# A change to a kernel

A Trainium2 kernel in raw Bass. Each change is traced through the code before it is run; then its result is given, and at the end why.

## The inputs

The reference program's inputs, by name, type and shape:

~~~text
x: float32 [8, 100, 512]
ctx_1024: float32 [8, 722, 512]
mask_BxS2_bk0: bool [8, 722]
L0_ffn_gate: float32 [512, 16]
L0_ffn_W1: float32 [16, 512, 1024]
L0_ffn_b1: float32 [16, 1024]
L0_ffn_W2: float32 [16, 1024, 512]
L0_ffn_b2: float32 [16, 512]
L1_xattn_ln_x_g: float32 [512]
L1_xattn_ln_x_b: float32 [512]
L1_xattn_ln_l_g: float32 [512]
L1_xattn_ln_l_b: float32 [512]
L1_xattn_q_gamma: float32 [64]
L1_xattn_k_gamma: float32 [64]
L1_xattn_W_q: float32 [512, 512]
L1_xattn_W_kv: float32 [512, 1024]
L1_xattn_W_out: float32 [512, 512]
L1_xattn_b_out: float32 [512]
L1_ffn_Wg: float32 [4, 512]
L1_ffn_bg: float32 [4]
L1_ffn_Wi: float32 [2048, 512]
L1_ffn_Wo: float32 [512, 2048]
L1_ffn_A: float32 [4, 4, 512]
L1_ffn_B: float32 [4, 2048, 4]
~~~

## The kernel

This version passes the check below. Parts that the changes do not touch are left out, as marked.

~~~python
import numpy as np
import concourse.bass as bass
from concourse import mybir
from contextlib import ExitStack
FP32 = mybir.dt.float32
BF16 = mybir.dt.bfloat16
FP16 = mybir.dt.float16
I32 = mybir.dt.int32
U32 = mybir.dt.uint32
ALU = mybir.AluOpType
ACT = mybir.ActivationFunctionType
AX = mybir.AxisListType.X
B, S, D = 8, 100, 512
C = 722
P = 128
KD = D // P
# ... lines 17 to 32 left out
XT = B * S
Q = P // 2
DQ = D // 2
# ... lines 36 to 43 left out
def allocator(nc, ctx):
# ... lines 45 to 49 left out
    def sb(name, shape, dt=FP32):
        return ctx.enter_context(nc.sbuf_tensor(name, shape, dt))
    def pb(name, shape):
# ... lines 53 to 55 left out
        bank = ctx.enter_context(nc.psum_tensor(name, [P, 512], FP32))[0:shape[0], 0:n]
        return bank if len(shape) == 2 else bank.rearrange("p (a b) -> p a b", b=shape[2])
    def sem(name):
        used.append(nc.alloc_semaphore(name))
        return used[-1]
# ... lines 61 to 67 left out
def keep_awake(pe, bank, square, n):
    for i in range(n):
        pe.matmul(bank[:, 0:P], square[:, :], square[:, :], start=True, stop=True)
def distances(nc, io, res):
    ctx = ExitStack()
    with ctx:
        sb, pb, sem = allocator(nc, ctx)
        x_sb, ident = res["x"], res["ident"]
        ones = res["ones"]
        xl = res["Wmem"][0:S, 0:B * D].rearrange("p (b d) -> p b d", d=D)
# ... lines 78 to 82 left out
        lens = res["Wmem"][0:S, B * D:B * D + B * S].rearrange("p (b s) -> p b s", s=S)
# ... lines 84 to 144 left out
        def _(sp):
            for g in range(B // 2):
                sp.dma_start(x_sb[:, 2 * g:2 * g + 2, :], io["x"][2 * g:2 * g + 2].rearrange("b s d -> s b d")).then_inc(x_in[g], 16)
# ... lines 148 to 196 left out
        def _(dve):
            link = make_linker(dve, res["dve_chain"])
            dve.memset(d2[:, :, :, :], 0.0).then_inc(zf, 1)
            for g in range(B // 2):
                bs = slice(2 * g, 2 * g + 2)
                dve.wait_ge(x_in[g], 16)
                layernorm_stats(link, dve, x_sb[:, bs, :], stats[:, bs, :], mv[:, bs, :], 2)
# ... lines 204 to 206 left out
                for b in (2 * g, 2 * g + 1):
                    dve.tensor_scalar(xl[:, b, :], x_sb[:, b, :], mv[:, b, 0:1], rstd[:, b:b + 1],
# ... lines 209 to 234 left out
            link(dve.scalar_tensor_tensor(length[:, :], mv[:, :, 1], float(D), length[:, :], ALU.mult, ALU.mult))
# ... lines 236 to 346 left out
def warp(nc, io, res):
    ctx = ExitStack()
    with ctx:
        sb, pb, sem = allocator(nc, ctx)
        ctx_rows, fill, ident = res["ctx_rows"], res["fill"], res["ident"]
# ... lines 352 to 371 left out
        gap_whole, blend_whole = [pb(f"gap{j}", [P, D]) for j in range(2)], [pb(f"blend{j}", [P, D]) for j in range(2)]
# ... lines 373 to 375 left out
        pidx_bank, pfil_bank = [pb(f"pidx{i}", [P, D]) for i in range(2)], [pb(f"pfil{i}", [P, D]) for i in range(2)]
        pidx, pfil = [bank[:, 0:2] for bank in pidx_bank], [bank[:, 0:KC] for bank in pfil_bank]
        whole = res["Wmem"]
        kept = whole[:, 0:B * D].rearrange("p (b d) -> p b d", d=D)
# ... lines 380 to 484 left out
        def read_index(act, b):
            act.wait_ge(idx_mm, b + 1)
            act.copy(idxf[:, b:b + 1], pidx[b % 2][:, 0:1])
            act.copy(t128[:, b:b + 1], pidx[b % 2][:, 1:2])
            act.copy(fill[:, b, :], pfil[b % 2][0:S, :]).then_inc(idx_rd, 1)
# ... lines 490 to 515 left out
        def scales(pool):
            pool.wait_ge(summed, B)
            pool.tensor_scalar(mean[:, :], total[:, :], -1.0 / D, None, ALU.mult).then_inc(mean_ok, 1)
            pool.wait_ge(squared0, B)
            pool.tensor_scalar(square[:, :], square[:, :], 1.0 / D, EPS, ALU.mult, ALU.add).then_inc(var_ok, 1)
# ... lines 521 to 542 left out
        def products(pe, n, parts):
# ... lines 544 to 551 left out
            for i in parts:
                bank, c, k = (kbank, vbank)[i // KD][u], i // KD * D, i % KD
                ins = pe.matmul(bank[:, :], lnT[u][:, k, :], Wkv[:, k, c:c + D], start=k == 0, stop=k == KD - 1)
            if parts[-1] == 2 * KD - 1:
                ins.then_inc(kv_mm, 1)
        def keep_keys(act, n):
# ... lines 558 to 560 left out
            act.copy(keys[n % 2], kbank[n % 2][:, :]).then_inc(k_ok, 1)
        def keep_values(act, n):
            if n >= 2:
                act.wait_ge(v_out[n % 2], 16 * (n // 2))
            act.copy(vals[n % 2], vbank[n % 2][:, :]).then_inc(v_ok, 1)
# ... lines 566 to 607 left out
        def keep_keys_T(act, n):
# ... lines 609 to 611 left out
            act.copy(keysT[n % 2], turned_n[:, :]).then_inc(keyT_ok, 1)
# ... lines 613 to 640 left out
        def keep_path(act, i):
            q0, q1 = copies[i]
            act.wait_ge(scanned_r, ST - q0)
            act.copy(path[:, :, q0:q1].rearrange("p a s -> p s a"), walk[:, q0:q1, NC - 2:0:-2]).then_inc(path_ok, 1)
# ... lines 645 to 790 left out
        ins = dve.bn_stats(stats[:, i, :], src[:, i, :])
    link(ins)
    for i in range(n):
        ins = dve.bn_aggr(mv[:, i, :], stats[:, i, :])
# ... lines 795 to 806 left out
def route(nc, io, res):
    ctx = ExitStack()
    with ctx:
        sb, pb, sem = allocator(nc, ctx)
        x_sb, ctx_rows, ident, ones = res["x"], res["ctx_rows"], res["ident"], res["ones"]
        NPF = 2
        pathb = res["pathb"]
        pathf = res["cost_mem"][:, B * D:B * D + NPF * CT * S].rearrange("p (t s) -> p t s", s=S)
        gate_w = sb("gate_w", [P, KD, E_N])
        xn = res["cost_mem"][0:S, 0:B * D].rearrange("p (b d) -> p b d", d=D)
# ... lines 817 to 827 left out
        before, all_rows = sb("before", [S, S], BF16), sb("all_rows", [S, S], BF16)
# ... lines 829 to 849 left out
        px_whole = [pb(f"px{i}", [P, D]) for i in range(2)]
# ... lines 851 to 863 left out
        def _(sp):
# ... lines 865 to 873 left out
            for b in range(B):
                sp.wait_ge(xn_ok, b + 1)
                sp.dma_start(res["sum_d"][b * S:(b + 1) * S, :], x_sb[:, b, :]).then_inc(kept_rows, 16)
# ... lines 877 to 879 left out
        def _(pool):
# ... lines 881 to 902 left out
            for i, to in enumerate((res["xg_sb"][:, 0, 0:DQ], res["xg_sb"][:, 1, 0:DQ], res["xg_sb"][:, 0, DQ:D])):
# ... lines 904 to 964 left out
        def _(act):
# ... lines 966 to 987 left out
            act.copy(kept_same, same)
            act.wait_ge(in_ok, TOPK)
            act.copy(kept_tile, in_tile)
        @block.vector
        def _(dve):
# ... lines 993 to 1020 left out
            for b in range(B):
# ... lines 1022 to 1025 left out
                dve.tensor_tensor(x_sb[:, b, :], x_sb[:, b, :], px[b % 2][:, :], ALU.add).then_inc(x_ok, 1)
# ... lines 1027 to 1029 left out
                link(dve.bn_stats(stats[:, b, :], x_sb[:, b, :]))
# ... lines 1031 to 1034 left out
                dve.tensor_scalar(xn[:, b, :], x_sb[:, b, :], mv[:, b, 0:1], rstd[:, b:b + 1], ALU.subtract, ALU.mult).then_inc(xn_ok, 1)
# ... lines 1036 to 1088 left out
def expert_parts(io, res, sb, sem, bank):
    x_sb, ident = res["x"], res["ident"]
    W1 = [res["W_first"], res["shared"][:, 0:KD * H].rearrange("p (k h) -> p k h", h=H)]
    W2 = [res["W_second"], res["shared"][:, KD * H:2 * KD * H].rearrange("p (j d) -> p j d", d=D)]
    HH, JH = H // 2, HJ // 2
# ... lines 1094 to 1097 left out
    raw, y_last, y_more = pieces[:, 2, 0:DQ], pieces[:, 2, DQ:D], pieces[:, 3, 0:DQ]
    b2 = [pieces[:, 4, u * DQ:(u + 1) * DQ] for u in range(2)]
    xT = pieces[:, 5, 0:KD * Q].rearrange("p (k s) -> p k s", s=Q)
    first_rows, rows, ahead = xg[:, 0, 0:DQ], xg[:, 1, 0:DQ], xg[:, 0, DQ:D]
    from_row, to_more, to_last = (sb(n, [P, 1], I32) for n in ("from_row", "to_more", "to_last"))
    pa = [bank[0][:, 0:DQ], bank[1][:, 0:DQ]]
    pt, px, py = bank[2:4], bank[4][:, 0:DQ], bank[5][:, 0:DQ]
    turned = [(i, n, half, (2 * i + n) + JH * half) for i in range(2) for n in range(2) for half in range(2)]
# ... lines 1106 to 1114 left out
    pgate = bank[6][:, 0:3 * CHUNKS]
# ... lines 1116 to 1125 left out
    def expert_sp(sp):
# ... lines 1127 to 1140 left out
        sp.dma_start(res["bout"][:, :], io["bout"].rearrange("(o d) -> o d", o=1).broadcast_to([S, D])).then_inc(res["vec_in"], 16)
# ... lines 1142 to 1157 left out
        for b in range(B):
            sp.dma_start(x_sb[:, b, :], res["sum_d"][b * S:(b + 1) * S, :]).then_inc(x_back[b], 16)
    def expert_pe(pe):
# ... lines 1161 to 1179 left out
        def second_layer(c, w):
            pe.wait_ge(py_rd, c)
            for i, n, half, j in turned:
# ... lines 1183 to 1237 left out
    def expert_act(act):
        def keep_rows(c):
            act.wait_ge(xt_mm, c + 2)
            act.wait_ge(a_mm[1], c + 1)
            act.copy(xT.rearrange("p (h m) s -> p m h s", h=2), px.rearrange("p (m h s) -> p m h s", m=2, h=2)).then_inc(xt_ok, 1)
        def pass_on(c):
            act.wait_ge(xg_in[2], 16 * c + 16)
            act.copy(rows, ahead).then_inc(rows_ok, 1)
            act.copy(from_row[:, :], res["gidx"][:, bass.ds(c + 3, 1)]).then_inc(from_ok, 1)
        act.wait_ge(xt_mm, 1)
        act.copy(xT.rearrange("p (h m) s -> p m h s", h=2), px.rearrange("p (m h s) -> p m h s", m=2, h=2)).then_inc(xt_ok, 1)
        act.wait_ge(a_mm[0], 1)
        act.copy(pre[:, 0:DQ], pa[0]).then_inc(a_rd[0], 1)
# ... lines 1251 to 1253 left out
        with act.Fori(0, E_N - 1, 2) as e:
            for u in range(2):
                c0, c1 = chunks_of(act, e + u)
                with act.Fori(c0 + 1, c1 + 1) as c:
                    act.wait_ge(t_mm, 2 * c - 1)
                    for i, n, half, j in turned[0:JH]:
# ... lines 1260 to 1263 left out
                    act.copy(pre[:, 0:DQ], pa[0]).then_inc(a_rd[0], 1)
                    keep_rows(c)
                    pass_on(c)
    def expert_dve(dve):
        def keep_second(c):
            dve.wait_ge(a_mm[1], c + 1)
            dve.tensor_copy(pre[:, DQ:D], pa[1]).then_inc(a_rd[1], 1)
        def hidden(c, e):
            dve.wait_ge(t_mm, 2 * c)
            for i, n, half, j in turned[JH:]:
# ... lines 1274 to 1339 left out
def attend(nc, io, res):
    ctx = ExitStack()
    with ctx:
        sb, pb, sem = allocator(nc, ctx)
        x_sb, ident, lat, att = res["x"], res["ident"], res["lat"], res["att"]
# ... lines 1345 to 1362 left out
        vc = part(B * D).rearrange("p (b d) -> p b d", d=D)
# ... lines 1364 to 1368 left out
        bank = [pb(f"ba{i}", [P, D]) for i in range(8)]
        turn_b, val_b, qk_b, sum_b = bank[0:2], bank[2:4], bank[4:7], bank[7]
        bs = [bank[4 + i][0:S, 0:NK] for i in range(4)]
        bp = [bank[i][:, 0:4 * S].rearrange("p (t s) -> p t s", s=S) for i in range(2)]
        bo = bank[2:4]
# ... lines 1374 to 1386 left out
        last_out, expert_sp, expert_pe, expert_act, expert_pool, expert_dve = expert_parts(io, res, sb, sem, bank)
        full_sp, full_pe, full_act, full_pool, full_dve = full_batches(io, res, sb, sem, bank, qT[:, :, :].rearrange("p k n -> p (k n)"))
# ... lines 1389 to 1414 left out
        def _(pool):
# ... lines 1416 to 1435 left out
            for b in range(B):
                pool.wait_ge(lat_ok, b + 1)
                pool.tensor_tensor(x_sb[:, b, :], x_sb[:, b, :], bout[:, :], ALU.add).then_inc(xb_ok, 1)
# ... lines 1439 to 1444 left out
        def _(pe):
# ... lines 1446 to 1452 left out
            def value_rows(b):
# ... lines 1454 to 1458 left out
                for k in range(KD):
                    ins = pe.matmul(val_b[b % 2][0:S, :], lnT[:, k, b * S:(b + 1) * S], Wkv[:, k, D:2 * D], start=k == 0, stop=k == KD - 1)
# ... lines 1461 to 1533 left out
            def turn_x(b, i):
# ... lines 1535 to 1537 left out
                for k in range(KD):
                    ins = pe.transpose(bank[i][:, k * P:k * P + S], xn[:, b % 2, k * P:(k + 1) * P], ident[0:S, 0:S])
                ins.then_inc(x_mm, 1)
            def logits(b, i):
# ... lines 1542 to 1546 left out
                for k in range(KD):
                    ins = pe.matmul(bank[i][0:S, 0:E_L + ER], xT[:, k, b * S:(b + 1) * S], res["WgA"][:, k, :], start=k == 0, stop=k == KD - 1)
                ins.then_inc(l_mm, 1)
            def low_T():
# ... lines 1551 to 1553 left out
                for b in range(HB):
                    ins = pe.transpose(bank[0][:, b * S:(b + 1) * S], res["low"][:, b, :], ident[0:S, 0:S])
                ins.then_inc(lt_mm, 1)
            def spread_weights(k):
# ... lines 1558 to 1563 left out
                pe.matmul(bank[1 - k][:, 0:NH2], res["ones"][0:S, :], res["wdiag"][k].rearrange("p b s -> p (b s)"), start=True, stop=True).then_inc(wb_mm, 1)
# ... lines 1565 to 1620 left out
        def _(act):
# ... lines 1622 to 1661 left out
            def keep_x(b, i):
                act.wait_ge(x_mm, b + 1)
                act.wait_ge(v_mm, B)
                act.activation(xT[:, :, b * S:(b + 1) * S], bank[i][:, :].rearrange("p (k s) -> p k s", k=KD)[:, :, 0:S],
# ... lines 1666 to 1695 left out
            for p in range(PAIRS + PB):
# ... lines 1697 to 1701 left out
                if p == TAIL + 1:
                    act.wait_ge(lt_mm, 1)
                    act.activation(lowT[:, 0:NH2], bank[0][:, 0:NH2], ACT.Copy).then_inc(lt_ok, 1)
                if p == TAIL + 2:
                    act.wait_ge(wb_mm, 2)
                    act.activation(wb[1][:, 0:NH2], bank[0][:, 0:NH2], ACT.Copy).then_inc(wb_ok[1], 1)
# ... lines 1708 to 1717 left out
        def _(dve):
            link = make_linker(dve, res["dve_chain"])
            def variances(m):
                for b in (2 * m, 2 * m + 1):
                    dve.wait_ge(x_back[b], 16)
                    ins = dve.bn_stats(stats[:, b, :], x_sb[:, b, :])
# ... lines 1724 to 1728 left out
            def normalise(m):
                dve.wait_ge(root_ok, m + 1)
                link(dve.reciprocal(rstd[:, 2 * m:2 * m + 2], rstd[:, 2 * m:2 * m + 2]))
                for b in (2 * m, 2 * m + 1):
                    dve.tensor_scalar(lat[:, b, :], x_sb[:, b, :], mv[:, b, 0:1], rstd[:, b:b + 1], ALU.subtract, ALU.mult).then_inc(lat_ok, 1)
# ... lines 1734 to 1776 left out
            def add_x(b):
                dve.wait_ge(w_mm, b + 1)
                dve.wait_ge(xb_ok, b + 1)
                dve.scalar_tensor_tensor(x_sb[:, b, :], bo[b % 2][0:S, :], few[0:S, b:b + 1], x_sb[:, b, :], ALU.mult, ALU.add).then_inc(out_ok, 1)
            def moments(b):
                dve.wait_ge(out_ok, b + 1)
                link(dve.bn_stats(res["stats_f"][:, b, :], x_sb[:, b, :]))
                dve.bn_aggr(res["mv_f"][:, b, :], res["stats_f"][:, b, :]).then_inc(mv_ok, 1)
            def norm_x(b):
# ... lines 1786 to 1789 left out
                dve.tensor_scalar(xn[:, b % 2, :], x_sb[:, b, :], res["mv_f"][:, b, 0:1], res["rs"][:, b:b + 1], ALU.subtract, ALU.mult).then_inc(xn_ok, 1)
            def keep_logits(b, i):
# ... lines 1792 to 1794 left out
                dve.tensor_tensor(res["lga"][:, b, :], bank[i][0:S, 0:E_L + ER], res["bgx"], ALU.add).then_inc(lg_ok, 1)
            for i in range(4):
                lowest(i)
            for p in range(PAIRS + PB):
# ... lines 1799 to 1827 left out
                if p == TAIL + 1:
                    dve.wait_ge(wb_mm, 1)
                    dve.tensor_copy(wb[0][:, 0:NH2], bank[1][:, 0:NH2]).then_inc(wb_ok[0], 1)
            keep_logits(NORMED - 1, 0)
def full_batches(io, res, sb, sem, bank, spare_cols):
# ... lines 1833 to 1837 left out
    ident, x_sb = res["ident"], res["x"]
# ... lines 1839 to 1849 left out
    q, o = part(D)[0:S, :], part(D)[0:S, :]
# ... lines 1851 to 1857 left out
    bt, b0, b1, p0, p1, bo = bank[0:6]
# ... lines 1859 to 1880 left out
    def full_pe(pe):
        def body(b, r):
# ... lines 1883 to 1890 left out
            def turned(dst, src, rr):
# ... lines 1892 to 1902 left out
            for t in range(NT):
                turn(turned(bt, rows[0:KR[t], t, :], KR[t]))
            for t in range(NT):
                for w in (Wkv[:, :, 0:D], Wkv[:, :, D:2 * D]):
                    turn(times(b0[0:KR[t], :], lambda k: lnT[:, k, cols[t]:cols[t] + KR[t]], w))
            turn(times(b0[0:S, :], lambda k: lnT[:, k, C:NKD], Wq))
            for t in range(NT):
                turn(turned(bt, rows[0:KR[t], t, :], KR[t]))
            turn(turned(bt, q[:, :], S))
# ... lines 1912 to 1928 left out
            turn(turned(bt, o[:, :], S))
# ... lines 1930 to 1953 left out
    def full_dve(dve):
# ... lines 1955 to 1959 left out
        def body(b, r):
# ... lines 1961 to 1975 left out
            dve.tensor_copy(rows[0:S, CT, :], x_sb[:, bass.ds(b, 1), :].rearrange("p o d -> p (o d)"))
# ... lines 1977 to 2003 left out
            def unit(x, rr):
                xh = x.rearrange("p (h d) -> p h d", d=DH)
                dve.tensor_tensor(sc[0:S, 0:D] if rr == S else prT[0:rr, 0:6, :].rearrange("p t s -> p (t s)")[:, 0:D], x, x, ALU.mult)
                sq = (sc[0:S, 0:D] if rr == S else prT[0:rr, 0:6, :].rearrange("p t s -> p (t s)")[:, 0:D]).rearrange("p (h d) -> p h d", d=DH)
# ... lines 2008 to 2034 left out
            for h in range(HEADS):
                take()
                for i, bank in enumerate((b0, b1)):
                    dve.tensor_tensor_reduce(out=sc[:, i * HALF:(i + 1) * HALF], in0=bank[0:S, 0:HALF], in1=bias[:, i * HALF:(i + 1) * HALF],
# ... lines 2039 to 2060 left out
            dve.tensor_tensor(x_sb[:, bass.ds(b, 1), :].rearrange("p o d -> p (o d)"), x_sb[:, bass.ds(b, 1), :].rearrange("p o d -> p (o d)"), b0[0:S, :], ALU.add)
# ... lines 2062 to 2066 left out
F, E_L, R_L = 2048, 4, 4
FJ = F // P
# ... lines 2069 to 2081 left out
    res["topi"] = part(B * 8)[0:S, :].bitcast(U32).rearrange("p (b c) -> p b c", b=B)
    res["topf"] = part(B * 8)[0:S, :].rearrange("p (b c) -> p b c", b=B)
    res["hot"] = [part(B * E_L)[0:S, :].rearrange("p (b e) -> p b e", b=B) for k in range(2)]
    res["lmax"], res["lsum"], res["rs"] = (part(B)[0:S, :] for i in range(3))
    res["iota_f"], res["bgx"], res["minus_half"] = part(E_L)[0:S, :], part(E_L + ER)[0:S, :], part(1)[0:S, :]
    res["mv_f"] = part(B * 2)[0:S, :].rearrange("p (b c) -> p b c", b=B)
    res["stats_f"] = part(B * 6)[0:S, :].rearrange("p (b c) -> p b c", b=B)
    res["WgA"] = part(KD * (E_L + ER)).rearrange("p (k c) -> p k c", k=KD)
    res["xn_f"] = res["tiles"][0:S, 0:2, :]
    res["Wi"] = [res["Wmem"][:, k * F:(k + 1) * F] for k in range(KD - 1)] + [res["tiles"][:, 4:8, :].rearrange("p t d -> p (t d)")]
class head_parts:
    def __init__(self, res):
        self.res = res
        self.sub_ok, self.exp_ok = res["head_sub"], res["head_exp"]
    def rows(self, name, g):
        return self.res[name][:, g * B // 2:(g + 1) * B // 2]
    def wide(self, name, g):
        return self.rows(name, g).unsqueeze(2).broadcast_to([S, B // 2, E_L])
    def largest(self, dve, link, g):
        score, lga = self.rows("score", g)[:, :, 0:E_L], self.rows("lga", g)[:, :, 0:E_L]
        link(dve.tensor_reduce(self.rows("lmax", g), lga, AX, ALU.max))
        dve.tensor_tensor(score, lga, self.wide("lmax", g), ALU.subtract).then_inc(self.sub_ok, 1)
    def exp(self, act, g):
        score = self.rows("score", g)[:, :, 0:E_L]
        act.wait_ge(self.sub_ok, g + 1)
        act.activation(score, score, ACT.Exp).then_inc(self.exp_ok, 1)
    def shares(self, dve, link, g):
        score = self.rows("score", g)[:, :, 0:E_L]
        dve.wait_ge(self.exp_ok, g + 1)
        link(dve.tensor_reduce(self.rows("lsum", g), score, AX, ALU.add))
        link(dve.reciprocal(self.rows("lsum", g), self.rows("lsum", g)))
        link(dve.tensor_tensor(score, score, self.wide("lsum", g), ALU.mult))
    def two_best(self, dve, link, g):
        score, top, topi = (self.rows(n, g) for n in ("score", "top", "topi"))
        for b in range(B // 2):
            ins = dve.max(top[:, b, :], score[:, b, :])
        link(ins)
        for b in range(B // 2):
            ins = dve.max_index(topi[:, b, :], top[:, b, :], score[:, b, :])
        link(ins)
    def one_hot(self, dve, link, g):
        topf, hot = self.rows("topf", g), [h[:, g * B // 2:(g + 1) * B // 2, :] for h in self.res["hot"]]
        link(dve.tensor_copy(topf, self.rows("topi", g)))
        for k in range(2):
            ins = dve.tensor_tensor(hot[k], self.res["iota_f"].unsqueeze(1).broadcast_to([S, B // 2, E_L]),
                                    topf[:, :, k:k + 1].broadcast_to([S, B // 2, E_L]), ALU.is_equal)
        link(ins)
        link(dve.tensor_tensor(hot[1], hot[1], hot[0], ALU.subtract))
    def low_rank(self, dve, g):
        for b in range(g * B // 2, (g + 1) * B // 2):
            for k in range(2):
                ins = dve.tensor_tensor(self.res["low"][:, b, :].rearrange("p (u k c) -> p u k c", u=2, k=2)[:, :, k, 0:ER].rearrange("p u (e r) -> p u e r", r=R_L),
                                        self.res["lga"][:, b, E_L:E_L + ER].rearrange("p (e r) -> p e r", r=R_L).unsqueeze(1).broadcast_to([S, 2, E_L, R_L]),
                                        self.res["hot"][k][:, b, :].unsqueeze(1).unsqueeze(3).broadcast_to([S, 2, E_L, R_L]), ALU.mult)
        return ins
    def weight_diag(self, dve, ident, g, k):
        return dve.tensor_tensor(self.res["wdiag"][k], ident[0:S, 0:S].unsqueeze(1).broadcast_to([S, B // 2, S]),
                                 self.rows("top", g)[:, :, k:k + 1].broadcast_to([S, B // 2, S]), ALU.mult)
def feed_forward(nc, io, res):
    ctx = ExitStack()
    with ctx:
        sb, pb, sem = allocator(nc, ctx)
        x_sb, ident, ones = res["x"], res["ident"], res["ones"]
        Wi, xn, xT, lowT, wb = res["Wi"], res["xn_f"], res["xT"], res["lowT"], res["wb"]
        tiles = res["tiles"]
        WoT, Bt = tiles[:, 8:8 + FJ, :], tiles[:, 8 + FJ:12 + FJ, :].rearrange("p t d -> p (t d)")
        NT4 = XT // 2
        room = tiles[:, 12 + FJ:SLOT_TILES + 2, :].rearrange("p t d -> p (t d)")
        h1, h2, hs = ([room[:, i * NT4:(i + 1) * NT4] for i in r] for r in (range(4), range(4, 6), range(6, 10)))
        outT = [sb(f"outT{k}", [P, NT4]) for k in range(KD)]
        LAST = B - 1
        head = head_parts(res)
        NBK, NPAIR = 4, FJ
        BACK_AT = FJ // 2 + 2
        bank = [pb(f"bf{i}", [P, 512]) for i in range(NBK)]
        acc = [pb(f"acc{i}", [P, 512]) for i in range(4)]
        turned = [bank[2 * (BACK_AT + b - 1) % NBK] for b in range(B // 2)] + bank
        w_in, wo_in = sem("wf_in"), [sem(f"wo_in{c}") for c in range(4)]
        (mv_ok, rs_step, rs_ok, xn_ok, t_mm, t_ok, l_mm, low_ok, lt_mm, lt_ok, rep_ok, wb_mm, wb_ok,
         base_mm, read1, d_mm, read2, hs_ok, acc_mm, acc_rd, out_s) = (sem("f_" + n) for n in (
# ... lines 2162 to 2167 stand in the diff
            for i in range(4):
# ... lines 2169 to 2178 stand in the diff
            pool.wait_ge(mv_ok, 1)
            pool.tensor_scalar(rs, res["mv_f"][:, LAST, 1:2], EPS, None, ALU.add).then_inc(rs_step, 1)
            pool.wait_ge(rs_step, 1)
            pool.tensor_tensor(rs, rs, res["minus_half"][:, 0:1], ALU.pow).then_inc(rs_ok, 1)
            for i in range(2 * FJ):
                pool.wait_ge(read2, i + 1)
                if i >= 4:
                    pool.wait_ge(acc_mm, i - 3)
                pool.tensor_tensor(hs[i % 4][:, :], h1[i % 4][:, :], h2[i % 2][:, :], ALU.add).then_inc(hs_ok, 1)
        @block.scalar
        def _(act):
            act.wait_ge(t_mm, 1)
            act.activation(xT[:, :, LAST * S:B * S], acc[0][:, :].rearrange("p (k s) -> p k s", k=KD)[:, :, 0:S], ACT.Copy).then_inc(t_ok, 1)
            head.exp(act, 1)
            act.wait_ge(lt_mm, 1)
            act.activation(lowT[:, NT4:XT], acc[2][:, 0:NT4], ACT.Copy).then_inc(lt_ok, 1)
# ... lines 2195 to 2206 stand in the diff
                pe.wait_ge(xn_ok, 1)
                for k in range(KD):
                    ins = pe.transpose(acc[0][:, k * P:k * P + S], xn[:, LAST % 2, k * P:(k + 1) * P], ident[0:S, 0:S])
                ins.then_inc(t_mm, 1)
            def logits_last():
                pe.wait_ge(t_ok, 1)
                for k in range(KD):
                    ins = pe.matmul(acc[1][0:S, 0:E_L + ER], xT[:, k, LAST * S:B * S], res["WgA"][:, k, :], start=k == 0, stop=k == KD - 1)
                ins.then_inc(l_mm, 1)
            def low_T():
                pe.wait_ge(low_ok, 1)
                for b in range(B // 2, B):
                    ins = pe.transpose(acc[2][:, (b % 4) * S:(b % 4 + 1) * S], res["low"][:, b, :], ident[0:S, 0:S])
                ins.then_inc(lt_mm, 1)
            def spread_weights(k):
                pe.wait_ge(rep_ok, k + 1)
                pe.matmul(acc[3 * (1 - k)][:, 0:NT4], ones[0:S, :], res["wdiag"][k].rearrange("p b s -> p (b s)"), start=True, stop=True).then_inc(wb_mm, 1)
            def base_x(i):
                g, f = i // FJ, i % FJ
                if i == 0:
                    pe.wait_ge(res["wi_in"], 16 * KD)
                if i >= NBK:
                    pe.wait_ge(read2, i - NBK + 1)
                for k in range(KD):
                    pe.matmul(bank[i % NBK][:, 0:NT4], Wi[k][:, f * P:(f + 1) * P], xT[:, k, g * NT4:(g + 1) * NT4], start=k == 0, stop=False)
                if i == 0:
                    turn_last()
                if i == 1:
                    logits_last()
                if i == 4:
                    low_T()
                if i == 5:
                    spread_weights(0)
                    spread_weights(1)
            def base(i):
                g, f = i // FJ, i % FJ
                r = 64 * (i % 2)
                if i == 0:
                    pe.wait_ge(w_in, 64)
                if i == FJ:
                    pe.wait_ge(lt_ok, 1)
                pe.matmul(bank[i % NBK][:, 0:NT4], Bt[r:r + ER, f * P:(f + 1) * P], lowT[r:r + ER, g * NT4:(g + 1) * NT4],
                          start=False, stop=True).then_inc(base_mm, 1)
            def second(i):
                g, f = i // FJ, i % FJ
                r = 64 * (i % 2) + 32
                pe.wait_ge(read1, i + 1)
                pe.matmul(bank[i % NBK][:, 0:NT4], Bt[r:r + ER, f * P:(f + 1) * P], lowT[r:r + ER, g * NT4:(g + 1) * NT4],
                          start=False, stop=True, skip_group_check=True).then_inc(d_mm, 1)
            def down(i):
                g, f = i // FJ, i % FJ
                pe.wait_ge(hs_ok, i + 1)
                if i == 0:
                    pe.wait_ge(wb_ok, 2)
                    pe.wait_ge(lt_ok, 1)
                if g == 0 and f % 4 == 0:
                    pe.wait_ge(wo_in[f // 4], 16)
                if g and f == 0:
                    pe.wait_ge(kept_act, 2)
                    pe.wait_ge(kept_dve, 2)
                for k in range(KD):
# ... lines 2268 to 2283 stand in the diff
                    pe.wait_ge(acc_rd, q - BACK_AT)
                if q < NPAIR:
                    for i in pair:
                        base_x(i)
                if q < NPAIR:
                    for i in pair:
                        base(i)
# ... lines 2291 to 2303 stand in the diff
            link(dve.bn_stats(res["stats_f"][:, LAST, :], x_sb[:, LAST, :]))
            dve.bn_aggr(res["mv_f"][:, LAST, :], res["stats_f"][:, LAST, :]).then_inc(mv_ok, 1)
            dve.wait_ge(rs_ok, 1)
            dve.tensor_scalar(xn[:, LAST % 2, :], x_sb[:, LAST, :], res["mv_f"][:, LAST, 0:1], res["rs"][:, LAST:B], ALU.subtract, ALU.mult).then_inc(xn_ok, 1)
            def second_head():
                dve.wait_ge(l_mm, 1)
                link(dve.tensor_tensor(res["lga"][:, LAST, :], acc[1][0:S, 0:E_L + ER], res["bgx"], ALU.add))
                head.largest(dve, link, 1)
                weigh(0, 0)
                weigh(1, 0)
                head.shares(dve, link, 1)
                head.two_best(dve, link, 1)
                head.one_hot(dve, link, 1)
                head.low_rank(dve, 1).then_inc(low_ok, 1)
                for k in range(2):
                    head.weight_diag(dve, ident, 1, k).then_inc(rep_ok, 1)
            def weigh(i, k):
                g = i // FJ
                if i == FJ and k == 0:
                    dve.wait_ge(wb_ok, 2)
                dve.wait_ge((base_mm, d_mm)[k], i + 1)
                if i >= (4, 2)[k]:
# ... lines 2326 to 2333 stand in the diff
                dve.wait_ge(back_mm, b + 1)
                dve.tensor_tensor(x_sb[:, b, :], x_sb[:, b, :], turned[b][0:S, :], ALU.add).then_inc(acc_rd, 1)
            for q in range(NPAIR + 1):
                if q:
                    weigh(2 * q - 2, 1)
                    weigh(2 * q - 1, 1)
                if q == 0:
                    second_head()
                elif q < NPAIR:
# ... lines 2343 to 2354 stand in the diff
        sb, pb, sem = allocator(nc, ctx)
        res = dict(scratch)
        res["x"] = sb("x_res", [S, B, D])
        res["ident"] = sb("ident", [P, P])
        res["ones"] = sb("ones", [P, P])
        res["idx_k"], res["pos"] = sb("idx_k", [P, B], I32), sb("pos_k", [P, CT, B])
        res["fill"] = sb("fill", [S, B, KC], BF16)
        res["edge"] = sb("edge", [P, B + 1])
        res["xg_sb"] = sb("xg_sb", [P, NG, D])
        res["gidx"], res["oidx"] = (res["xg_sb"][:, 2, i * NTB:(i + 1) * NTB].bitcast(I32) for i in range(2))
        res["gate_s"] = res["xg_sb"][:, 2, 2 * NTB:3 * NTB]
        res["Wmem"] = sb("Wmem", [P, 2 * KD * H])
        res["W_first"] = res["Wmem"][:, 0:KD * H].rearrange("p (k h) -> p k h", h=H)
        res["W_second"] = res["Wmem"][:, KD * H:2 * KD * H].rearrange("p (j d) -> p j d", d=D)
        res["w1_in"], res["w2_in"] = [sem(f"w1_in{u}") for u in range(2)], [sem(f"w2_in{u}") for u in range(2)]
        res["xg_in"] = [sem(f"xg_in{i}") for i in range(NG)]
        res["table"] = sb("table", [S, 2 * (E_N + 1)], I32)
        res["flag"], res["runs"], res["few"] = sb("flags", [P, B + 1], I32), sb("runs_n", [P, B + 1], I32), sb("few", [P, B])
        res["wi_in"], res["head_sub"], res["head_exp"] = sem("wi_in"), sem("head_sub"), sem("head_exp")
        res["wkv_in"], res["wq_in"], res["wo_in"], res["vec_in"] = sem("wkv_att"), sem("wq_att"), sem("wo_att"), sem("vec_in")
        res["x_back"] = [sem(f"x_back{b}") for b in range(B)]
        res["c_in"] = sem("c_in")
        res["rows_in"] = [sem(f"rows_in{b}") for b in range(B)]
        res["path_in"] = [sem(f"path_in{b}") for b in range(B)]
        res["p_out"] = [sem(f"p_out{b}") for b in range(B)]
        res["dve_chain"] = [sem("dve_chain"), 0]
        res["sel"] = res["Wmem"][:, 0:B * CT * KC // 2].bitcast(BF16).rearrange("p (b t c) -> p b t c", t=CT, c=KC)
        with ExitStack() as rows:
            res["cost_mem"] = rows.enter_context(nc.sbuf_tensor("cost_mem", [P, (BL + 1) * ST], FP32))
            distances(nc, io, res)
            res["reach_mem"] = rows.enter_context(nc.sbuf_tensor("reach_mem", [P, (ST + 1) * (BL + 1)], FP32))
            res["ctx_rows"] = rows.enter_context(nc.sbuf_tensor("ctx_rows", [P, B * CT, D], FP32))
            res["path_sb"] = res["ctx_rows"][:, (B - 1) * CT:B * CT, :].rearrange("p t d -> p (t d)")[:, 0:BL * ST // 2].bitcast(BF16).rearrange("p (a s) -> p a s", s=ST)
            res["pathb"] = res["reach_mem"][:, 0:B * CT * S // 2].bitcast(BF16).rearrange("p (t s) -> p t s", s=S)
            with nc.sbuf_tensor("keysT1", [P, D], FP32) as keysT1:
                res["keysT1"] = keysT1
                warp(nc, io, res)
            route(nc, io, res)
        res["kbias"] = sb("kbias", [S, B, NK])
        res["att"] = sb("att", [P, B, D])
        res["tiles"] = sb("tiles", [P, SLOT_TILES + 2, KD * P])
        res["lat"] = res["tiles"][0:S, 0:B, :]
        res["shared"] = sb("shared", [P, 2 * KD * H])
        share_head(res)
        first, second = res["W_first"], res["W_second"]
        res["Wkv"], res["Wq"], res["Wo"] = first[:, :, :], second[:, 0:KD, :], second[:, KD:2 * KD, :]
        res["vec"], res["qk_scale"], res["bout"] = sb("vec", [P, 4, KD]), sb("qk_scale", [P, 1]), sb("bout", [S, D])
        res["gammas"] = sb("gammas", [P, 2])
        attend(nc, io, res)
        feed_forward(nc, io, res)
def kernel(**inputs):
    import numpy as _np
    import concourse.bacc as _bacc
    from concourse import mybir as _mybir
    from concourse.bass_utils import run_bass_kernel_spmd as _run
    nc = _bacc.Bacc("TRN2", target_bir_lowering=False, num_devices=1)
    ctx_rows = _np.ascontiguousarray(inputs["ctx_1024"])
    arrays = {"x": _np.ascontiguousarray(inputs["x"]), "ctx": ctx_rows,
              "gate": _np.ascontiguousarray(inputs["L0_ffn_gate"]),
              "W1": _np.ascontiguousarray(inputs["L0_ffn_W1"]), "W2": _np.ascontiguousarray(inputs["L0_ffn_W2"]),
              "b2": _np.ascontiguousarray(inputs["L0_ffn_b2"]),
              "b1T": _np.ascontiguousarray(inputs["L0_ffn_b1"].reshape(16, 8, 128).transpose(2, 0, 1)).reshape(128, 128),
              "maskT": _np.ascontiguousarray(inputs["mask_BxS2_bk0"].T),
              "mask": _np.ascontiguousarray(inputs["mask_BxS2_bk0"]),
              "vec": _np.ascontiguousarray(_np.stack([inputs["L1_xattn_ln_" + n] for n in ("x_g", "x_b", "l_g", "l_b")])
                                           .reshape(4, 4, 128).transpose(2, 0, 1)),
              "gammas": _np.ascontiguousarray(_np.stack([_np.concatenate([inputs["L1_xattn_" + n]] * 2) for n in ("q_gamma", "k_gamma")], 1)),
              "Wq": _np.ascontiguousarray(inputs["L1_xattn_W_q"]), "Wkv": _np.ascontiguousarray(inputs["L1_xattn_W_kv"]),
              "Wout": _np.ascontiguousarray(inputs["L1_xattn_W_out"]), "bout": _np.ascontiguousarray(inputs["L1_xattn_b_out"]),
              "WgA": _np.ascontiguousarray(_np.concatenate([inputs["L1_ffn_Wg"], _np.asarray(inputs["L1_ffn_A"]).reshape(16, 512)]).T),
              "bg": _np.ascontiguousarray(inputs["L1_ffn_bg"]), "WiT": _np.ascontiguousarray(inputs["L1_ffn_Wi"].T),
              "WoT": _np.ascontiguousarray(inputs["L1_ffn_Wo"].T),
              "Bt": _np.ascontiguousarray(_np.asarray(inputs["L1_ffn_B"]).transpose(0, 2, 1)).reshape(16, 2048),
              "ctxT": _np.ascontiguousarray(_np.concatenate([ctx_rows.transpose(0, 2, 1)[:, :, t::6] for t in range(6)], axis=2))}
    io = {n: nc.dram_tensor("in_" + n, a.shape, _mybir.dt.from_np(a.dtype), kind="ExternalInput").ap() for n, a in arrays.items()}
    io["out"] = nc.dram_tensor("out", (8, 100, 512), FP32, kind="ExternalOutput").ap()
    sc = {"dist": nc.dram_tensor("dist", (8, CP, ST), FP32, kind="Internal").ap(),
          "xn_d": nc.dram_tensor("xn_d", (XT, D), FP32, kind="Internal").ap(),
          "sum_d": nc.dram_tensor("sum_d", (XT + P, D), FP32, kind="Internal").ap(),
          "k_d": nc.dram_tensor("k_d", (8, P, D), FP32, kind="Internal").ap(),
          "v_d": nc.dram_tensor("v_d", (8, P, D), FP32, kind="Internal").ap(),
# ... lines 2436 to 2439 left out
~~~

## The check

Each version is built for the chip and then run in the instruction-level simulator with its race detector on. The run must end, and the outputs must be finite and agree with the reference within bounds. A version can fail by a data race, a semaphore race, a deadlock, NaN or inf, wrong values, a read of memory that it has not written, or a refusal by the build. The simulator fills memory that was never written with NaN and refuses most reads of bytes that still belong to an earlier tile. The race detector takes semaphore waits and drains, with what follows from them, as order. Queue order serves between TensorE's matmuls and transposes, except in the row-tile case below; on another engine it does not order a compute instruction's write after an earlier compute instruction's read, whatever the distance. It also counts as data races, when nothing orders them, two engines on one PSUM bank and 32-partition quadrant, reads included; two matmuls from different row tiles of one tiling mode into one bank and quadrant; and two Pool instructions in which different Q7 cores both read or both write the same 16 partitions, the cores being counted from each operand's start partition. A wait on an engine's compute instruction covers its earlier compute instructions. Most reads of SBUF or PSUM bytes last written under another tensor's name are refused, padding included.

## Change 1, to the kernel above

~~~diff
--- before.py
+++ after.py
@@ -2162,6 +2162,8 @@
              "mv_ok", "rs_step", "rs_ok", "xn_ok", "t_mm", "t_ok", "l_mm", "low_ok", "lt_mm", "lt_ok",
              "rep_ok", "wb_mm", "wb_ok", "base_mm", "read1", "d_mm", "read2", "hs_ok", "acc_mm", "acc_rd", "out_s"))
         kept_act, kept_dve, back_mm = sem("f_kept_act"), sem("f_kept_dve"), sem("f_back_mm")
+        last_mm, part_mm, part_rd, out_a = sem("f_last_mm"), sem("f_part_mm"), sem("f_part_rd"), sem("f_out_a")
+        PAST = KD * P // 2
         block = ctx.enter_context(nc.Block())
         @block.sync
         def _(sp):
@@ -2169,10 +2171,14 @@
                 sp.dma_start(Bt[32 * i:32 * i + ER, :], io["Bt"]).then_inc(w_in, 16)
             for c in range(4):
                 sp.dma_start(WoT[:, 4 * c:4 * c + 4, :], io["WoT"][4 * c * P:(4 * c + 4) * P, :].rearrange("(j p) d -> p j d", p=P)).then_inc(wo_in[c], 16)
-            for b in range(B):
+            for b in range(B // 2):
                 sp.wait_ge(acc_rd, b + 1)
                 sp.dma_start(io["out"][b], x_sb[:, b, :]).then_inc(out_s, 16)
-            sp.wait_ge(out_s, 16 * B)
+            for b in range(B // 2, B, 2):
+                sp.wait_ge(part_rd, b - B // 2 + 1)
+                sp.wait_ge(acc_rd, b + 1)
+                sp.dma_start(io["out"][b], x_sb[:, b, :]).then_inc(out_s, 16)
+            sp.wait_ge(out_s, 16 * (B // 2 + B // 4))
         @block.gpsimd
         def _(pool):
             rs = res["rs"][:, LAST:B]
@@ -2195,12 +2201,18 @@
             for k in range(2):
                 act.wait_ge(wb_mm, k + 1)
                 act.activation(wb[k][:, NT4:XT], acc[3 * (1 - k)][:, 0:NT4], ACT.Copy).then_inc(wb_ok, 1)
-            for g in range(2):
-                act.wait_ge(acc_mm, FJ * (g + 1))
-                if g:
-                    act.wait_ge(back_mm, 4)
-                for k in (0, 2):
-                    act.copy(outT[k][:, :], acc[k][:, 0:NT4]).then_inc(kept_act, 1)
+            act.wait_ge(acc_mm, FJ)
+            for k in (0, 2):
+                act.copy(outT[k][:, :], acc[k][:, 0:NT4]).then_inc(kept_act, 1)
+            act.wait_ge(back_mm, 4)
+            for k in (0, 1, 3):
+                act.wait_ge(last_mm, k + 1)
+                act.copy(outT[k][:, :], acc[k][:, 0:NT4]).then_inc(kept_act, 1)
+            for b in range(B // 2 + 1, B, 2):
+                act.wait_ge(part_rd, b - B // 2 + 1)
+                act.wait_ge(acc_rd, b + 1)
+                act.dma_start(io["out"][b], x_sb[:, b, :]).then_inc(out_a, 16)
+            act.wait_ge(out_a, 16 * (B // 4))
         @block.tensor
         def _(pe):
             def turn_last():
@@ -2268,16 +2280,32 @@
                     ins = pe.matmul(acc[k][:, 0:NT4], WoT[:, f, k * P:(k + 1) * P], hs[i % 4][:, :], start=f == 0, stop=f == FJ - 1)
                 ins.then_inc(acc_mm, 1)
             def turn_back(b):
-                if b % 4 == 0:
-                    pe.wait_ge(kept_act, 2 * (b // 4) + 2)
-                    pe.wait_ge(kept_dve, 2 * (b // 4) + 2)
-                if b < B // 2:
-                    pe.wait_ge(read2, 2 * (BACK_AT + b - 1) + 1)
-                if b == B // 2:
-                    pe.wait_ge(acc_rd, B // 2)
+                if b == 0:
+                    pe.wait_ge(kept_act, 2)
+                    pe.wait_ge(kept_dve, 2)
+                pe.wait_ge(read2, 2 * (BACK_AT + b - 1) + 1)
                 for k in range(KD):
                     ins = pe.transpose(turned[b][0:S, k * P:(k + 1) * P], outT[k][:, (b % 4) * S:(b % 4 + 1) * S], ident[:, :])
                 ins.then_inc(back_mm, 1)
+            def down_last():
+                pe.wait_ge(hs_ok, 2 * FJ)
+                for k in range(KD):
+                    for f in (FJ - 2, FJ - 1):
+                        ins = pe.matmul(acc[k][:, 0:NT4], WoT[:, f, k * P:(k + 1) * P], hs[(FJ + f) % 4][:, :], start=False, stop=f == FJ - 1)
+                    ins.then_inc(last_mm, 1)
+                    if k:
+                        turn_part(k - 1)
+                turn_part(KD - 1)
+            def turn_part(k):
+                if k == 0:
+                    pe.wait_ge(acc_rd, B // 2)
+                if k == 2:
+                    pe.wait_ge(kept_dve, 3)
+                else:
+                    pe.wait_ge(kept_act, (3, 4, 0, 5)[k])
+                for b in range(B // 2, B):
+                    ins = pe.transpose(turned[b][0:S, k * P:(k + 1) * P], outT[k][:, (b % 4) * S:(b % 4 + 1) * S], ident[:, :])
+                ins.then_inc(part_mm, 1)
             for q in range(NPAIR + 2):
                 pair = (2 * q, 2 * q + 1)
                 if 0 <= q - 1 - BACK_AT < B // 2:
@@ -2291,13 +2319,12 @@
                 if 1 <= q <= NPAIR:
                     for i in pair:
                         second(i - 2)
-                if q >= 2:
+                if 2 <= q <= NPAIR:
                     down(2 * q - 4)
                     if 0 <= q - BACK_AT < B // 2:
                         turn_back(q - BACK_AT)
                     down(2 * q - 3)
-            for b in range(B // 2, B):
-                turn_back(b)
+            down_last()
         @block.vector
         def _(dve):
             link = make_linker(dve, res["dve_chain"])
@@ -2326,8 +2353,8 @@
                     dve.wait_ge(hs_ok, i - (3, 1)[k])
                 dve.scalar_tensor_tensor((h1[i % 4], h2[i % 2])[k][:, :], bank[i % NBK][:, 0:NT4], 0.0, wb[k][:, g * NT4:(g + 1) * NT4],
                                          ALU.max, ALU.mult).then_inc((read1, read2)[k], 1)
-            def keep_out(g):
-                dve.wait_ge(acc_mm, FJ * (g + 1))
+            def keep_first():
+                dve.wait_ge(acc_mm, FJ)
                 for k in (1, 3):
                     dve.tensor_copy(outT[k][:, :], acc[k][:, 0:NT4]).then_inc(kept_dve, 1)
             def finish(b):
@@ -2343,12 +2370,17 @@
                     weigh(2 * q, 0)
                     weigh(2 * q + 1, 0)
                 if q == BACK_AT - 1:
-                    keep_out(0)
+                    keep_first()
                 if 0 <= q - BACK_AT < B // 2:
                     finish(q - BACK_AT)
-            keep_out(1)
-            for b in range(4, B):
-                finish(b)
+            dve.wait_ge(last_mm, 3)
+            dve.tensor_copy(outT[2][:, :], acc[2][:, 0:NT4]).then_inc(kept_dve, 1)
+            dve.wait_ge(part_mm, 2)
+            for b in range(B // 2, B):
+                dve.tensor_tensor(x_sb[:, b, 0:PAST], x_sb[:, b, 0:PAST], turned[b][0:S, 0:PAST], ALU.add).then_inc(part_rd, 1)
+            dve.wait_ge(part_mm, KD)
+            for b in range(B // 2, B):
+                dve.tensor_tensor(x_sb[:, b, PAST:D], x_sb[:, b, PAST:D], turned[b][0:S, PAST:D], ALU.add).then_inc(acc_rd, 1)
 def build(nc, io, scratch):
     ctx = ExitStack()
     with ctx:
~~~

### Trace

1. The diff, in order.
   - Four semaphores `last_mm`, `part_mm`, `part_rd`, `out_a`, and `PAST = 256`.
   - SP: stores of batches 0 to 3 as before, then batches 4 and 6 behind `part_rd` and `acc_rd`; the final wait becomes 16 * 6.
   - ACT: first-half copies of `acc[0]`, `acc[2]`, then copies of `acc[0]`, `acc[1]`, `acc[3]` behind `last_mm`, then stores of batches 5 and 7.
   - PE: `turn_back` is narrowed to batches 0 to 3; new `down_last` and `turn_part`; the q loop's `down` stops at q = NPAIR.
   - DVE: `keep_out` becomes `keep_first`; a copy of `acc[2]`, then two column halves of additions from `turned[4..7]`.

2. Down products. FJ is 16 (F = 2048, P = 128), so NPAIR is 16. With `if 2 <= q <= NPAIR`, q = 2 runs items 0 and 1, q = 10 runs 16 and 17, and q = 16 runs 28 and 29. `down_last` takes f = 14 and 15 with `hs[(FJ + f) % 4]`, which are slots 2 and 3, matching items 30 and 31. It uses `start=False`, and stop falls on f = 15. Is any producer short of increments? Pool at i = 31 waits `acc_mm` 28, and `down` delivers 30. `hs_ok` 32 needs `read2` 32, hence `d_mm` 32, which `second(31)` gives at q = 16, before `down_last`. The sums are complete and nothing stalls.

3. First half. `turn_back(0)` at q = 10 waits `kept_act` 2 and `kept_dve` 2; ACT gives two after `acc_mm` 16, and DVE gives two in `keep_first` at q = 9. Items up to 15 are finished at PE's q = 9, so `acc_mm` 16 is reachable. The removed `b == B // 2` wait on `acc_rd` reappears in `turn_part(0)`. The second-half conditions on `kept_*` become per-k waits there.

4. Counts of the tail. PE order is: k = 0 matmuls (`last_mm` 1), k = 1 matmuls (2), `turn_part(0)`, k = 2 matmuls (3), `turn_part(1)`, k = 3 matmuls (4), `turn_part(2)`, `turn_part(3)`. ACT copies k = 0, 1, 3 after `last_mm` 1, 2, 4, raising `kept_act` to 3, 4, 5. These match `(3, 4, 0, 5)[k]`. DVE copies k = 2 after `last_mm` 3, raising `kept_dve` to 3. Each wait is satisfied by something issued earlier on another queue, so no cycle appears.

5. Does overwriting `outT` collide with `turn_back` reads? ACT waits `back_mm` 4 first. DVE waits `last_mm` 3, an increment on a PE instruction behind all four `turn_back` calls. The earlier ACT write of `outT[2]` is ordered through PE's `kept_act` wait. Closed by those waits.

6. The accumulator banks. While ACT copies `acc[0]`, PE writes `acc[1]`, another bank; `acc[2]` read by DVE sits beside `acc[3]` written by PE, again another bank. Four `bf` and four `acc` banks make eight, each allocated as [P, 512]. No overlap here, since each `acc[k]` is finished when its `last_mm` fires.

7. The `bf` banks as transpose targets. `turned` for batches 4 to 7 is `bank[0..3]`. Their last weigh reads are items 28 to 31, covered by `hs_ok` 32, since Pool waits `read2`. The `finish` reads for batches 0 to 3 are covered by `acc_rd` 4 in `turn_part(0)`. So the first write into each bank is ordered after all old readers.

8. Now the reads of the new transposes. Every `turn_part(k)` writes all four banks: `turned[b][0:S, k * P:(k + 1) * P]` for b = 4 to 7. DVE runs `dve.wait_ge(part_mm, 2)`, which holds once `turn_part(0)` and `turn_part(1)` are done, and then reads `turned[b][0:S, 0:PAST]`, columns 0 to 255 of `bank[0]` to `bank[3]`, partitions 0 to 99. Meanwhile `turn_part(2)` writes columns 256 to 383 and `turn_part(3)` columns 384 to 511 of those same banks and partitions. Does something hold PE back until DVE's reads end?

9. Candidates for that order. `turn_part(2)` waits `kept_dve` 3; that increment is on the `acc[2]` copy, which precedes DVE's `part_mm` 2 wait, so it says nothing of the later reads. `turn_part(3)` waits `kept_act` 5; ACT's copy of `acc[3]` waits only `last_mm` 4. The additions raise `part_rd`, on which only SP and ACT's stores wait; PE never waits on it. In the other direction, DVE's first addition waits 2, not 4, so it is not after `turn_part(2)` or `turn_part(3)` either. The pair is unordered both ways.

10. Do disjoint columns save it? One bank is 512 fp32 per partition, so both halves share a bank, and partitions 0 to 99 touch all four quadrants in both accesses. The Trainium skill's PSUM page states that a TensorE write and a VectorE access to one bank and quadrant at the same time collide even at disjoint columns, and that the hardware neither stalls nor arbitrates. The check counts exactly that pair as a data race.

11. Is the overlap also likely in time? When `part_mm` reaches 2, PE goes on to the k = 3 matmuls and then the transposes, while DVE performs four additions over 256 columns. The windows lie close together, but the order is absent regardless of timing.

12. Remaining places. Batch 4 stores wait `part_rd` 1 and `acc_rd` 5; batch 7 waits 4 and 8, so both halves of each row are written first. `out_s` ends at 96 for six stores and `out_a` at 32 for two. Each semaphore has one incrementing engine, or DMAs whose full total is awaited. The two DVE halves touch disjoint `x_sb` columns. Transposes overwrite only their own columns, so the data would be right if nothing collided.

13. Weighing: values, counts and liveness hold up. The missing order between DVE's first-half additions and `turn_part(2)` and `turn_part(3)` on `bank[0]` to `bank[3]` stands on every schedule as far as waits go. The forecast is a data race by a PSUM bank conflict.

Verdict before the run: it fails with a data race (chance of passing: 4 in 100).

### Result

The version failed with a data race.

~~~text
PsumBankConflict: PSUM bank conflict (core 0): PE WRITE(bf0) and the earlier DVE READ(bf0) both use PSUM bank 0, partitions 0-31, and nothing orders them: the earlier instruction is DVE instruction #1757 and engine PE is only synchronized with DVE instructions through #1756.
Prior Instruction I-10155 : DVE TensorTensor wait:S[f_part_mm]>=2 out=[dt.float32@x_res_set+2048:[[4096, 100], [1, 256]]] in=[dt.float32@x_res_set+2048:[[4096, 100], [1, 256]], dt.float32@bf0_set:[[512, 100], [1, 256]]] op=AluOpType.add  update:S[f_part_rd]++1
Current Instruction I-9898 :  PE Matmult wait:S[f_kept_dve]>=3 out=[dt.float32@bf0_set+256:[[512, 100], [1, 128]]] in=[dt.float32@ident_set:[[128, 128], [1, 128]], dt.float32@outT2_set:[[400, 128], [1, 100]]] start_tensor_calc=True stop_tensor_calc=True is_transpose=True tile_size=(128, 128) tile_position=(0, 0) 
~~~

## Trying a fix

Steps 8 to 10 found it: DVE #1757, `I-10155`, is the first addition on `bf0` after `f_part_mm` 2, and PE `I-9898` is `turn_part(2)`'s transpose at column 256. Its `f_kept_dve` 3 covers DVE only through #1756. A wait on `part_rd` per bank supplies the order.

~~~diff
--- before.py
+++ after.py
@@ -2305,4 +2305,6 @@
                     pe.wait_ge(kept_act, (3, 4, 0, 5)[k])
                 for b in range(B // 2, B):
+                    if k == 2:
+                        pe.wait_ge(part_rd, b - B // 2 + 1)
                     ins = pe.transpose(turned[b][0:S, k * P:(k + 1) * P], outT[k][:, (b % 4) * S:(b % 4 + 1) * S], ident[:, :])
                 ins.then_inc(part_mm, 1)
~~~

Each `turn_part(2)` transpose now follows the addition that read its bank, and `turn_part(3)` comes behind all four. The additions need only `part_mm` 2, raised by `turn_part(1)` before these waits, so no cycle forms. `part_rd` reaches 4, raised by DVE alone. The second halves still wait `part_mm` 4. The remaining risk is a second fault that the first one hid; the order of `outT` and `acc` looks closed. Chance of passing: 93 in 100.

The patched version passed the check.

The run confirms the missing order: with a `part_rd` wait before each `turn_part(2)` transpose the check passes; the patched version was not run on a chip. The patch cures the fault, per bank, and `turn_part(3)` follows by queue order. It gives up the overlap of these transposes with the addition on the same bank; the k = 3 matmuls may still run beside the additions. The order could also be made on VectorE's side, with the first additions waiting for `part_mm` 4, but that would hold them back until every transpose is done and so undo the split.

## Why change 1 failed

The deciding rule is the Trainium skill's PSUM page, with the check's own statement: two engines on one bank and quadrant need an order, disjoint columns included.

Before the change, `finish(b)` waited `back_mm` b + 1, which `turn_back(b)` raised only after the last of its four transposes. VectorE therefore read a bank when TensorE had filled all of its columns.

On a chip, such a collision raises an error without stalling, and by the PSUM page colliding reads mostly return wrong data. Whether the windows overlap there was not run.

The trace in hindsight. The forecast was right. Steps 8 and 9 decided it and hold: each `turn_part` writes all four banks, and `kept_dve` 3 lies before the additions. Step 10 gave the bank rule, and it holds.

Recounted: `turn_part(0)` follows the k = 1 matmuls; `turned[4..7]` are `bank[0..3]`; `out_s` ends at 96 and `out_a` at 32.

The failing run settles that disjoint columns do not save the pair in this check. The pass of the patched version, which keeps the `last_mm`, `kept_dve` and `kept_act` counts of the tail, supports the counts in steps 2 to 5 for the simulator only. Step 11's overlap in time was not run on a chip. Step 6's eight separate banks lean partly on left-out allocator lines.

To carry over. When a tail is split so that VectorE or ScalarE reads finished columns of a PSUM tile while TensorE is still to fill others, check whether both column ranges share a bank and quadrant. If they do, the two need an order: the reader can wait until the writes are done, or the writer can wait for an increment on the read itself or on a later compute instruction of the reading engine; one on an earlier instruction does not cover the read.
